# A change to a kernel

A Trainium2 kernel in Tile for eight cores. Each change is traced through the code before it is run; then its result is given, and at the end why.

## The inputs

From the reference program:

~~~python
kernel_name = 'mk_flamingo_gated_d1_seqx_r4_88210a'
~~~

The reference program's inputs, by name, type and shape, before any split over the cores:

~~~text
x: bfloat16 [4, 512, 512]
ctx_1024: bfloat16 [4, 512, 256]
g_xattn: bfloat16 [1]
g_ffn: bfloat16 [1]
L0_xattn_in_proj_w: bfloat16 [512, 256]
L0_xattn_conv_w: bfloat16 [512, 4]
L0_xattn_conv_b: bfloat16 [512]
L0_xattn_x_proj_w: bfloat16 [48, 512]
L0_xattn_dt_proj_w: bfloat16 [512, 16]
L0_xattn_dt_proj_b: bfloat16 [512]
L0_xattn_A_log: bfloat16 [512, 16]
L0_xattn_D: bfloat16 [512]
L0_ffn_gate_w: bfloat16 [8, 512]
L0_ffn_wd: bfloat16 [8, 128, 512]
L0_ffn_bd: bfloat16 [8, 128]
L0_ffn_wu: bfloat16 [8, 512, 128]
L0_ffn_bu: bfloat16 [8, 512]
L0_ffn_ws_d: bfloat16 [128, 512]
L0_ffn_bs_d: bfloat16 [128]
L0_ffn_ws_u: bfloat16 [512, 128]
L0_ffn_bs_u: bfloat16 [512]
~~~

## The kernel

This version passes the check below.

~~~python
import concourse.bass as bass
from concourse import mybir
from concourse.masks import make_identity
from concourse.libnrt import (
    PhysicalAddress,
    get_dma_mask_from_physical,
    logical_to_physical_core_id,
    TRN2_NUM_CORES_PER_NODE as NODE,
)
from concourse.kernels.custom_comms.operand import DstId, remote_transfer
AF = mybir.ActivationFunctionType
ALU = mybir.AluOpType
f32 = mybir.dt.float32
bf = mybir.dt.bfloat16
POOL = mybir.EngineType.Pool
P = 128
L = 512
NS = 16
TC = 256
NCH = L // TC
NB = TC // P
GRP = 4
def input_shard_spec():
    return {
        "x": (("core_a", "core_b"), None, None),
        "ctx_1024": (("core_a", "core_b"), None, None),
        "L0_xattn_dt_proj_w": ("hbm", None),
        "L0_xattn_dt_proj_b": ("hbm",),
        "L0_xattn_A_log": ("hbm", None),
        "L0_xattn_D": ("hbm",),
    }
def _engines(src, dst, want, taken=0):
    free = get_dma_mask_from_physical(src, dst) & ~taken
    es = [e for e in range(16) if free >> e & 1][:want]
    assert len(es) == want
    return sum(1 << e for e in es)
def kernel(tc, ins, outs):
    nc = tc.nc
    out = outs[0]
    x, ctx = ins["x"], ins["ctx_1024"]
    V, S, G, T = nc.vector, nc.scalar, nc.gpsimd, nc.tensor
    groups = [list(range(8))]
    pid = nc.sync.partition_id()
    par = pid % 2
    own = par * 256
    oth = 256 - own
    pidall = pid
    pids = nc.scalar.partition_id()
    pars = pids % 2
    owns = pars * 256
    oths = 256 - owns
    from contextlib import ExitStack
    with ExitStack() as es:
        cst = es.enter_context(tc.sbuf_pool(name="cst", bufs=1))
        wk = es.enter_context(tc.sbuf_pool(name="wk", bufs=2))
        hp = es.enter_context(tc.sbuf_pool(name="hp", bufs=12))
        atp = es.enter_context(tc.sbuf_pool(name="atp", bufs=32))
        hcp = es.enter_context(tc.sbuf_pool(name="hcp", bufs=4))
        psB = es.enter_context(tc.psum_pool(name="psB", bufs=3))
        psY = es.enter_context(tc.psum_pool(name="psY", bufs=2))
        psF = es.enter_context(tc.psum_pool(name="psF", bufs=3))
        def ftile(shape, dtype=f32):
            return psF.tile(shape, dtype, name="f", tag="f")
        def btile(shape, dtype=f32):
            return psB.tile(shape, dtype, name="pb", tag="pb")
        wz = cst.tile([P, 512], bf, name="wz")
        V.memset(wz[:], 0.0)
        ident = cst.tile([P, P], bf, name="ident")
        make_identity(nc, ident[:])
        identf = cst.tile([P, P], f32, name="identf")
        G.tensor_copy(out=identf[:], in_=ident[:])
        mhalf = cst.tile([P, 1], f32, name="mhalf")
        G.memset(mhalf[:], -0.5)
        ebase = cst.tile([P, 2, NS], f32, name="ebase")
        G.memset(ebase[:], 2.718281828459045)
        onesf = cst.tile([P, P], f32, name="onesf")
        G.memset(onesf[:], 1.0)
        W = ins["L0_xattn_in_proj_w"]
        CW = ins["L0_xattn_conv_w"]
        CB = ins["L0_xattn_conv_b"]
        XP = ins["L0_xattn_x_proj_w"]
        ctxT = cst.tile([P, 2, L], bf, name="ctxT")
        nc.sync.dma_start_transpose(out=ctxT[:], in_=ctx[0])
        WTs = []
        for i, o in enumerate((own, oth)):
            w_ = cst.tile([P, 2, 256], bf, name=f"WT{i}")
            nc.sync.dma_start_transpose(out=w_[:], in_=W[bass.ds(o, 256), :])
            WTs.append(w_)
        xp = cst.tile([48, 2, 256], bf, name="xp")
        cws, cbs = [], []
        for i, o in enumerate((owns, oths)):
            cw = cst.tile([P, 2, 4], bf, name=f"cw{i}")
            nc.scalar.dma_start(out=cw[:], in_=CW[bass.ds(o, 256), :].rearrange("(a p) k -> p a k", p=P))
            cws.append(cw)
        dtw = cst.tile([P, 2, 16], bf, name="dtw")
        nc.scalar.dma_start(out=dtw[:], in_=ins["L0_xattn_dt_proj_w"][:].rearrange("(a p) r -> p a r", p=P))
        for i, o in enumerate((owns, oths)):
            nc.scalar.dma_start(out=xp[:, i, :], in_=XP[:, bass.ds(o, 256)])
        for i, o in enumerate((owns, oths)):
            cb = cst.tile([P, 2], bf, name=f"cb{i}")
            nc.scalar.dma_start(out=cb[:], in_=CB[bass.ds(o, 256)].rearrange("(a p) -> p a", p=P))
            cbs.append(cb)
        gts = cst.tile([P, 2], bf, name="gts")
        alog = cst.tile([P, 2, NS], bf, name="alog")
        nc.gpsimd.dma_start(out=alog[:], in_=ins["L0_xattn_A_log"][:].rearrange("(a p) n -> p a n", p=P))
        dtb = cst.tile([P, 2], bf, name="dtb")
        nc.gpsimd.dma_start(out=dtb[:], in_=ins["L0_xattn_dt_proj_b"][:].rearrange("(a p) -> p a", p=P))
        nc.gpsimd.dma_start(out=gts[:, 0:1], in_=ins["g_xattn"][:].unsqueeze(0).to_broadcast([P, 1]))
        nc.gpsimd.dma_start(out=gts[:, 1:2], in_=ins["g_ffn"][:].unsqueeze(0).to_broadcast([P, 1]))
        dsk = cst.tile([P, 2], bf, name="dsk")
        nc.gpsimd.dma_start(out=dsk[:], in_=ins["L0_xattn_D"][:].rearrange("(a p) -> p a", p=P))
        xz = cst.tile([P, 2, 512], bf, name="xz")
        nc.scalar.dma_start(out=xz[:], in_=x[0, bass.ds(owns, 256), :].rearrange("(a p) l -> p a l", p=P))
        wdT = cst.tile([P, 4, 1152], bf, name="wdT")
        wuT = cst.tile([P, 1, 4608], bf, name="wuT")
        nc.sync.dma_start_transpose(out=wdT[:, :, 0:1024], in_=ins["L0_ffn_wd"][:].rearrange("e b d -> (e b) d"))
        nc.sync.dma_start_transpose(out=wdT[:, :, 1024:1152], in_=ins["L0_ffn_ws_d"][:])
        warm = psY.tile([P, 512], f32, name="py")
        def warmup(k):
            for _ in range(k):
                T.matmul(warm[:], wz[:, 0:P], wz[:], start=True, stop=True)
        warmup(14)
        cdg = []
        for a in range(4):
            cd_ = cst.tile([P, 4, P], bf, name=f"cdg{a}")
            eng = V if a < 2 else G
            eng.tensor_tensor(
                out=cd_[:],
                in0=ident[:].unsqueeze(1).to_broadcast([P, 4, P]),
                in1=cws[a // 2][:, a % 2, :].unsqueeze(2).to_broadcast([P, 4, P]),
                op=ALU.mult,
            )
            cdg.append(cd_)
        cbf = cst.tile([P, 4], f32, name="cbf")
        for i in range(2):
            V.tensor_copy(out=cbf[:, 2 * i : 2 * i + 2], in_=cbs[i][:])
        dtbf = cst.tile([P, 2], f32, name="dtbf")
        G.tensor_copy(out=dtbf[:], in_=dtb[:])
        nA = cst.tile([P, 2, NS], f32, name="nA")
        G.tensor_tensor(out=nA[:], in0=ebase[:], in1=alog[:], op=ALU.pow)
        G.tensor_scalar(out=nA[:], in0=nA[:], scalar1=-1.0, scalar2=None, op0=ALU.mult)
        tg = cst.tile([P, 2], f32, name="tg")
        ddiag = cst.tile([P, 2, P], bf, name="ddiag")
        G.tensor_tensor(
            out=ddiag[:],
            in0=ident[:].unsqueeze(1).to_broadcast([P, 2, P]),
            in1=dsk[:].unsqueeze(2).to_broadcast([P, 2, P]),
            op=ALU.mult,
        )
        dtwT = cst.tile([16, 256], bf, name="dtwT")
        pw = ftile([16, 256], bf)
        for a in range(2):
            T.transpose(pw[:, a * P : (a + 1) * P], dtw[:, a, :], ident[:])
        V.tensor_copy(out=dtwT[:], in_=pw[:])
        xpT = cst.tile([P, 4, 48], bf, name="xpT")
        px = ftile([P, 4, 48], bf)
        for a in range(4):
            T.transpose(px[:, a, :], xp[:, a // 2, (a % 2) * P : (a % 2 + 1) * P], ident[0:48, 0:48])
        V.tensor_copy(out=xpT[:], in_=px[:])
        WdT = cst.tile([P, 4, 256], bf, name="WdT")
        for i in range(2):
            pv = ftile([P, 2, 256])
            for a in range(2):
                T.matmul(pv[:, a, :], xp[0:16, i, a * P : (a + 1) * P], dtwT[:], start=True, stop=True)
            S.copy(out=WdT[:, 2 * i : 2 * i + 2, :], in_=pv[:])
        def ln_stats(src, tagn):
            st = wk.tile([P, 6], f32, name="st", tag=tagn + "s")
            V.bn_stats(out=st[:], in_=src)
            mv = wk.tile([P, 2], f32, name="mv", tag=tagn + "m")
            V.bn_aggr(out=mv[:], in_=st[:])
            ve = wk.tile([P, 1], f32, name="ve", tag=tagn + "e")
            V.tensor_scalar(out=ve[:], in0=mv[:, 1:2], scalar1=1e-5, scalar2=None, op0=ALU.add)
            rs = wk.tile([P, 1], f32, name="rs", tag=tagn + "r")
            G.tensor_tensor(out=rs[:], in0=ve[:], in1=mhalf[:], op=ALU.pow)
            nb = wk.tile([P, 1], f32, name="nb", tag=tagn + "n")
            V.scalar_tensor_tensor(out=nb[:], in0=mv[:, 0:1], scalar=-1.0, in1=rs[:], op0=ALU.mult, op1=ALU.mult)
            return rs, nb, mv
        xs = []
        for a in range(4):
            xs_ = cst.tile([P, 4 + L], bf, name=f"xs{a}")
            G.memset(xs_[:, 0:4], 0.0)
            xs.append(xs_)
        u = [cst.tile([P, L], bf, name=f"u{a}") for a in range(4)]
        S.activation(out=tg[:], in_=gts[:], func=AF.Tanh)
        def in_proj(a):
            pp = ftile([P, L])
            for k in range(2):
                T.matmul(pp[:], WTs[a // 2][:, k, (a % 2) * P : (a % 2 + 1) * P], ctxT[:, k, :], start=(k == 0), stop=(k == 1))
            V.tensor_copy(out=xs[a][:, 4:], in_=pp[:])
        def conv(a):
            pc = ftile([P, L])
            for k in range(4):
                T.matmul(pc[:], cdg[a][:, k, :], xs[a][:, 1 + k : 1 + k + L], start=(k == 0), stop=(k == 3))
            S.activation(out=u[a][:], in_=pc[:], func=AF.Silu, bias=cbf[:, a : a + 1])
        pd = [btile([P, L]) for _ in range(2)]
        pC = btile([16, L])
        def proj(k):
            for a in range(2):
                T.matmul(pd[a][:], WdT[:, k, a * P : (a + 1) * P], u[k][:], start=(k == 0), stop=(k == 3))
            T.matmul(pC[:], xpT[:, k, 32:48], u[k][:], start=(k == 0), stop=(k == 3))
        in_proj(0)
        in_proj(1)
        conv(0)
        in_proj(2)
        conv(1)
        proj(0)
        in_proj(3)
        conv(2)
        proj(1)
        conv(3)
        proj(2)
        sz = cst.tile([P, 2, 512], bf, name="sz")
        for a in range(2):
            rs, nb, _ = ln_stats(xz[:, a, :], "z")
            S.activation(out=sz[:, a, :], in_=xz[:, a, :], func=AF.Silu, scale=rs[:, 0:1], bias=nb[:, 0:1])
        proj(3)
        delta = [cst.tile([P, L], f32, name=f"delta{a}") for a in range(2)]
        du = [cst.tile([P, L], bf, name=f"du{a}") for a in range(2)]
        duT = [cst.tile([P, L // P, P], bf, name=f"duT{a}") for a in range(2)]
        for a in range(2):
            S.activation(out=delta[a][:], in_=pd[a][:], func=AF.Softplus, bias=dtbf[:, a : a + 1])
        cs = cst.tile([16, L], bf, name="cs")
        V.tensor_copy(out=cs[:], in_=pC[:])
        cd = nc.dram_tensor("cd", [NS, L], bf, kind="Internal")
        nc.sync.dma_start(out=cd[:], in_=cs[:])
        Cb = [[cst.tile([P, GRP, TC], bf, name=f"Cb{c}{g}") for g in range(NS // GRP)] for c in range(NCH)]
        def cload(c, g):
            nc.sync.dma_start(
                out=Cb[c][g][:],
                in_=cd[g * GRP : (g + 1) * GRP, c * TC : (c + 1) * TC].unsqueeze(0).to_broadcast([P, GRP, TC]),
            )
        for g in range(NS // GRP):
            cload(0, g)
        bt = cst.tile([P, L // P, NS, 2], bf, name="bt")
        pB = ftile([P, L // P, NS])
        for tb in range(L // P):
            for k in range(4):
                T.matmul(pB[:, tb, :], u[k][:, tb * P : (tb + 1) * P], xpT[:, k, 16:32], start=(k == 0), stop=(k == 3))
        V.tensor_copy(out=bt[:], in_=pB[:].unsqueeze(3).to_broadcast([P, L // P, NS, 2]))
        dgB = [[cst.tile([P, GRP, P], bf, name=f"dgB{tb}{g}") for g in range(NS // GRP)] for tb in range(L // P)]
        def mk_dgB(tb, g):
            V.tensor_tensor(
                out=dgB[tb][g][:].rearrange("p n (q r) -> p n q r", r=2),
                in0=ident[:].rearrange("p (q r) -> p q r", r=2).unsqueeze(1).to_broadcast([P, GRP, 64, 2]),
                in1=bt[:, tb, g * GRP : (g + 1) * GRP].unsqueeze(2).to_broadcast([P, GRP, 64, 2]),
                op=ALU.mult,
            )
        for j in range(NB):
            mk_dgB(j, 0)
        for a in range(2):
            V.tensor_tensor(out=du[a][:], in0=delta[a][:], in1=u[a][:], op=ALU.mult)
            pq = ftile([P, L // P, P], bf)
            for tb in range(L // P):
                T.transpose(pq[:, tb, :], du[a][:, tb * P : (tb + 1) * P], ident[:])
            (V.tensor_copy if a == 0 else S.copy)(out=duT[a][:], in_=pq[:])
        nc.sync.dma_start_transpose(out=wuT[:, :, 0:4096], in_=ins["L0_ffn_wu"][:].rearrange("e d b -> (e d) b"))
        nc.sync.dma_start_transpose(out=wuT[:, :, 4096:4608], in_=ins["L0_ffn_ws_u"][:])
        for g in range(NS // GRP):
            cload(1, g)
        xr = cst.tile([P, NCH, 512], bf, name="xr")
        nc.sync.dma_start(
            out=xr[:],
            in_=x[0].rearrange("(c h t) d -> h t c d", c=NCH, h=2)[bass.ds(par, 1)].squeeze(0),
        )
        gw = cst.tile([8, 512], bf, name="gw")
        nc.gpsimd.dma_start(out=gw[:], in_=ins["L0_ffn_gate_w"][:])
        bd9 = cst.tile([9, P], bf, name="bd9")
        nc.gpsimd.dma_start(out=bd9[0:8, :], in_=ins["L0_ffn_bd"][:])
        nc.gpsimd.dma_start(out=bd9[8:9, :], in_=ins["L0_ffn_bs_d"][:].unsqueeze(0))
        bu9 = cst.tile([9, 512], bf, name="bu9")
        nc.gpsimd.dma_start(out=bu9[0:8, :], in_=ins["L0_ffn_bu"][:])
        nc.gpsimd.dma_start(out=bu9[8:9, :], in_=ins["L0_ffn_bs_u"][:].unsqueeze(0))
        sel = cst.tile([9, 9, P], bf, name="sel")
        G.tensor_copy(out=sel[:], in_=ident[0:9, 0:9].unsqueeze(2).to_broadcast([9, 9, P]))
        szT = cst.tile([P, 4, 256], bf, name="szT")
        gwT = cst.tile([P, 4, 8], f32, name="gwT")
        S8 = cst.tile([P, 8], f32, name="S8")
        def late_setup():
            for tb in range(4):
                pz = ftile([P, 256], bf)
                for a in range(2):
                    T.transpose(pz[:, a * P : (a + 1) * P], sz[:, a, tb * P : (tb + 1) * P], ident[:])
                S.activation(out=szT[:, tb, :], in_=pz[:], func=AF.Copy, scale=tg[:, 0:1])
            pg = ftile([P, 4, 8], bf)
            for k in range(4):
                T.transpose(pg[:, k, :], gw[:, k * P : (k + 1) * P], ident[0:8, 0:8])
            S.copy(out=gwT[:], in_=pg[:])
            ps8 = ftile([P, 8])
            for k in range(4):
                T.matmul(ps8[:], onesf[:], gwT[:, k, :], start=(k == 0), stop=(k == 3))
            S.copy(out=S8[:], in_=ps8[:])
        hprev = [[None] * (NS // GRP) for _ in range(2)]
        pys = {}
        def ssm_start(c):
            py = psY.tile([P, NB, 256], f32, name="py")
            pys[c] = py
            for a in range(2):
                for j in range(NB):
                    tb = c * NB + j
                    T.matmul(
                        py[:, j, a * P : (a + 1) * P],
                        u[a][:, tb * P : (tb + 1) * P],
                        ddiag[:, a, :],
                        start=(a == 0 and j == 0),
                        stop=False,
                    )
        def ssm(c, a, g):
            py = pys[c]
            ts = slice(c * TC, (c + 1) * TC)
            fin = a == 1 and g == NS // GRP - 1
            h = hp.tile([P, GRP, TC], bf, name="h")
            hc = hcp.tile([P, GRP, TC], bf, name="hc")
            def reduce(i0, n):
                for i in range(i0, i0 + n):
                    for j in range(NB):
                        T.matmul(
                            py[:, j, a * P : (a + 1) * P],
                            hc[:, i, j * P : (j + 1) * P],
                            ident[:],
                            start=False,
                            stop=(fin and i == GRP - 1 and j == NB - 1),
                        )
            for q in range(GRP // 2):
                n0 = 2 * q
                pb = btile([P, 2, TC])
                for j in range(NB):
                    tb = c * NB + j
                    T.matmul(
                        pb[:, :, j * P : (j + 1) * P],
                        duT[a][:, tb, :],
                        dgB[tb][g][:, n0 : n0 + 2, :],
                        start=True,
                        stop=True,
                    )
                for i in range(n0, n0 + 2):
                    n = g * GRP + i
                    at = atp.tile([P, TC], f32, name="at")
                    S.activation(out=at[:], in_=delta[a][:, ts], func=AF.Exp, scale=nA[:, a, n : n + 1])
                    init = 0.0 if c == 0 else hprev[a][g][:, i, TC - 1 : TC]
                    V.tensor_tensor_scan(
                        out=h[:, i, :],
                        data0=at[:],
                        data1=pb[:, i - n0, :],
                        initial=init,
                        op0=ALU.mult,
                        op1=ALU.add,
                    )
                    if fin:
                        V.tensor_tensor(out=hc[:, i, :], in0=h[:, i, :], in1=Cb[c][g][:, i, :], op=ALU.mult)
                        reduce(i, 1)
            if not fin:
                G.tensor_tensor(out=hc[:], in0=h[:], in1=Cb[c][g][:], op=ALU.mult)
                reduce(0, GRP)
            hprev[a][g] = h
        def gate_y(c):
            yg = wk.tile([P, NB, 256], bf, name="yg")
            V.tensor_tensor(out=yg[:], in0=pys[c][:], in1=szT[:, c * NB : (c + 1) * NB, :], op=ALU.mult)
            return yg
        def exchange(c, yg):
            rx, sem = rxs[c], cc.sems[c]
            if True:
                for arm in tc.SwitchCoreId([POOL], n=4 * NODE):
                    me = arm.logical % 8
                    first = arm.logical - me
                    base = me - me % 2
                    tr, taken = [], 0
                    for j in range(2):
                        ph = logical_to_physical_core_id(first + base + j, arm.node_id_4, trn_type="TRN2")
                        pa = PhysicalAddress.from_phys(ph)
                        m = _engines(arm.pa.phys, ph, 8, taken)
                        taken |= m
                        tr.append(
                            remote_transfer(
                                dst_ids=[DstId(rid=pa.rid, pnc=pa.pnc)],
                                dma_engine_mask=m,
                                remote_sem=sem.sem,
                                src=yg[:, j, :],
                                dst=rx[:, (me % 2) * 256 : (me % 2 + 1) * 256],
                            )
                        )
                    cc.remote_dma_fused(tr)
                cc.wait_inc(sem, 16, acquire=[rx[:]])
            return rx
        def ffn(c, rx, alloc, early):
            x2 = wk.tile([P, 512], f32, name="x2")
            V.tensor_tensor(out=x2[:], in0=xr[:, c, :], in1=rx[:], op=ALU.add)
            phs = {}
            def bias(grp):
                n = 4 if grp < 2 else 1
                ph = alloc([P, n, P])
                T.matmul(ph[:], bd9[:], sel[:, grp * 4 : grp * 4 + n, :], start=True, stop=False)
                phs[grp] = ph
            if early:
                for grp in range(3):
                    bias(grp)
            rs, nb, mv = ln_stats(x2[:], "f")
            xn = wk.tile([P, 512], bf, name="xn")
            S.activation(out=xn[:, 0:256], in_=x2[:, 0:256], func=AF.Identity, scale=rs[:, 0:1], bias=nb[:, 0:1])
            V.tensor_scalar(out=xn[:, 256:512], in0=x2[:, 256:512], scalar1=rs[:, 0:1], scalar2=nb[:, 0:1], op0=ALU.mult, op1=ALU.add)
            pf = ftile([P, 4, P])
            for k in range(4):
                T.transpose(pf[:, k, :], x2[:, k * P : (k + 1) * P], identf[:])
            x2T = wk.tile([P, 4, P], f32, name="x2T")
            S.copy(out=x2T[:], in_=pf[:])
            pT = ftile([P, 4, P], bf)
            for k in range(4):
                T.transpose(pT[:, k, :], xn[:, k * P : (k + 1) * P], ident[:])
            xnT = wk.tile([P, 4, P], bf, name="xnT")
            V.tensor_copy(out=xnT[:], in_=pT[:])
            def down(grp):
                if not early:
                    bias(grp)
                ph = phs[grp]
                for i, e in enumerate(range(grp * 4, min(grp * 4 + 4, 9))):
                    for k in range(4):
                        T.matmul(ph[:, i, :], wdT[:, k, e * P : (e + 1) * P], xnT[:, k, :], start=False, stop=(k == 3 and e in (3, 7, 8)))
            down(0)
            plg = ftile([P, 8])
            for k in range(4):
                T.matmul(plg[:], x2T[:, k, :], gwT[:, k, :], start=(k == 0), stop=(k == 3))
            down(1)
            nm = wk.tile([P, 1], f32, name="nm")
            V.tensor_scalar(out=nm[:], in0=mv[:, 0:1], scalar1=-1.0, scalar2=None, op0=ALU.mult)
            lg = wk.tile([P, 8], f32, name="lg")
            V.scalar_tensor_tensor(out=lg[:], in0=S8[:], scalar=nm[:, 0:1], in1=plg[:], op0=ALU.mult, op1=ALU.add)
            m8 = wk.tile([P, 8], f32, name="m8")
            V.max(out=m8[:], in_=lg[:])
            hb = wk.tile([P, 1], f32, name="hb")
            V.tensor_scalar(out=hb[:], in0=m8[:, 0:1], scalar1=m8[:, 1:2], scalar2=-0.5, op0=ALU.add, op1=ALU.mult)
            lc = wk.tile([P, 8], f32, name="lc")
            V.tensor_scalar(out=lc[:], in0=lg[:], scalar1=hb[:, 0:1], scalar2=rs[:, 0:1], op0=ALU.add, op1=ALU.mult)
            tnh = wk.tile([P, 8], f32, name="tnh")
            S.activation(out=tnh[:], in_=lc[:], func=AF.Tanh)
            V.tensor_scalar(out=tnh[:], in0=tnh[:], scalar1=1.0, scalar2=0.5, op0=ALU.add, op1=ALU.mult)
            cmb = wk.tile([P, 9], bf, name="cmb")
            G.memset(cmb[:, 8:9], 1.0)
            V.scalar_tensor_tensor(out=cmb[:, 0:8], in0=lg[:], scalar=m8[:, 1:2], in1=tnh[:], op0=ALU.is_ge, op1=ALU.mult)
            ges = []
            for grp in (0, 1):
                ge = wk.tile([P, 4, P], bf, name=f"ge{grp}")
                S.activation(out=ge[:], in_=phs[grp][:], func=AF.Gelu)
                ges.append(ge)
            down(2)
            pcT = ftile([9, P], bf)
            T.transpose(pcT[:], cmb[:], ident[:])
            cT = wk.tile([9, P], bf, name="cT")
            V.tensor_copy(out=cT[:], in_=pcT[:])
            hT = [wk.tile([P, 4 if grp < 2 else 1, P], bf, name=f"hT{grp}") for grp in range(3)]
            pbcs = []
            for grp in range(2):
                pbc = ftile([P, 4, P])
                for i in range(4):
                    T.matmul(pbc[:, i, :], sel[:, grp * 4 + i, :], cT[:], start=True, stop=True)
                pbcs.append(pbc)
            for grp in (0, 1):
                V.tensor_tensor(out=hT[grp][:], in0=ges[grp][:], in1=pbcs[grp][:], op=ALU.mult)
            S.activation(out=hT[2][:], in_=phs[2][:], func=AF.Gelu)
            po = ftile([P, 512])
            T.matmul(po[:], cT[:], bu9[:], start=True, stop=False)
            for e in (8, 0, 1, 2, 3, 4, 5, 6, 7):
                T.matmul(po[:], hT[e // 4][:, e % 4, :], wuT[:, 0, e * 512 : (e + 1) * 512], start=False, stop=(e == 7))
            fo = wk.tile([P, 512], bf, name="fo")
            V.scalar_tensor_tensor(out=fo[:], in0=po[:], scalar=tg[:, 1:2], in1=x2[:], op0=ALU.mult, op1=ALU.add)
            return fo
        def gather(c, fo):
            R, sem = Rs[c], cc.sems[NCH + c]
            if True:
                for arm in tc.SwitchCoreId([POOL], n=4 * NODE):
                    me = arm.logical % 8
                    first = arm.logical - me
                    ph = logical_to_physical_core_id(first, arm.node_id_4, trn_type="TRN2")
                    pa = PhysicalAddress.from_phys(ph)
                    cc.remote_dma_fused(
                        [
                            remote_transfer(
                                dst_ids=[DstId(rid=pa.rid, pnc=pa.pnc)],
                                dma_engine_mask=_engines(arm.pa.phys, ph, 8),
                                remote_sem=sem.sem,
                                src=fo[:],
                                dst=R[:, me, :],
                            )
                        ]
                    )
                    if me == 0:
                        cc.wait_inc(sem, 64, acquire=[R[:]])
            with tc.If(pidall == 0):
                ov = out.rearrange("b (c h t) d -> c h t b d", c=NCH, h=2)
                rv = R[:].rearrange("p (b h) d -> h p b d", h=2)
                for hh in range(2):
                    nc.sync.dma_start(out=ov[c, hh], in_=rv[hh])
        rxs = [cst.tile([P, 512], bf, name=f"rx{c}") for c in range(NCH)]
        Rs = [cst.tile([P, 8, 512], bf, name=f"R{c}") for c in range(NCH)]
        cc = es.enter_context(
            tc.collective(replica_groups=groups, shared_outs=[t[:] for t in rxs + Rs], sems=2 * NCH)
        )
        NG = NS // GRP
        order = [(a, g) for a in range(2) for g in range(NG)]
        ssm_start(0)
        for a, g in order:
            ssm(0, a, g)
            if a == 0 and g + 1 < NG:
                for j in range(NB):
                    mk_dgB(j, g + 1)
            if a == 0 and g == 1:
                late_setup()
            if a == 1:
                for j in range(NB):
                    mk_dgB(NB + j, g)
        yg = gate_y(0)
        ssm_start(1)
        ssm(1, 0, 0)
        rx = exchange(0, yg)
        ssm(1, 0, 1)
        ssm(1, 0, 2)
        ssm(1, 0, 3)
        fo0 = ffn(0, rx, ftile, False)
        for g in range(NG):
            ssm(1, 1, g)
        yg = gate_y(1)
        rx = exchange(1, yg)
        gather(0, fo0)
        fo1 = ffn(1, rx, btile, True)
        gather(1, fo1)
~~~

## The check

Each version is built for the chip and then run in the instruction-level simulator with its race detector on. The run must end, and the outputs must be finite and agree with the reference within bounds. A version can fail by a data race, a semaphore race, a deadlock, NaN or inf, wrong values, a read of memory that it has not written, or a refusal by the build. The simulator fills memory that was never written with NaN and refuses most reads of bytes that still belong to an earlier tile. Tile gives a tile its slot at its first write; tiles of one tag take their slots in the order in which the code first writes them, while other ready work may be reordered; a deadlock over slots is found when the kernel is built.

## Change 1, to the kernel above

~~~diff
--- before.py
+++ after.py
@@ -53,12 +53,13 @@
     with ExitStack() as es:
         cst = es.enter_context(tc.sbuf_pool(name="cst", bufs=1))
         wk = es.enter_context(tc.sbuf_pool(name="wk", bufs=2))
-        hp = es.enter_context(tc.sbuf_pool(name="hp", bufs=12))
-        atp = es.enter_context(tc.sbuf_pool(name="atp", bufs=32))
-        hcp = es.enter_context(tc.sbuf_pool(name="hcp", bufs=4))
+        hp = es.enter_context(tc.sbuf_pool(name="hp", bufs=11))
+        atp = es.enter_context(tc.sbuf_pool(name="atp", bufs=20))
+        hcp = es.enter_context(tc.sbuf_pool(name="hcp", bufs=6))
         psB = es.enter_context(tc.psum_pool(name="psB", bufs=3))
         psY = es.enter_context(tc.psum_pool(name="psY", bufs=2))
         psF = es.enter_context(tc.psum_pool(name="psF", bufs=3))
+        es.enter_context(tc.manual_schedule())
         def ftile(shape, dtype=f32):
             return psF.tile(shape, dtype, name="f", tag="f")
         def btile(shape, dtype=f32):
@@ -67,14 +68,13 @@
         V.memset(wz[:], 0.0)
         ident = cst.tile([P, P], bf, name="ident")
         make_identity(nc, ident[:])
-        identf = cst.tile([P, P], f32, name="identf")
-        G.tensor_copy(out=identf[:], in_=ident[:])
+        xs = []
+        for a in range(4):
+            xs_ = cst.tile([P, 4 + L], bf, name=f"xs{a}")
+            G.memset(xs_[:, 0:4], 0.0)
+            xs.append(xs_)
         mhalf = cst.tile([P, 1], f32, name="mhalf")
         G.memset(mhalf[:], -0.5)
-        ebase = cst.tile([P, 2, NS], f32, name="ebase")
-        G.memset(ebase[:], 2.718281828459045)
-        onesf = cst.tile([P, P], f32, name="onesf")
-        G.memset(onesf[:], 1.0)
         W = ins["L0_xattn_in_proj_w"]
         CW = ins["L0_xattn_conv_w"]
         CB = ins["L0_xattn_conv_b"]
@@ -86,16 +86,16 @@
             w_ = cst.tile([P, 2, 256], bf, name=f"WT{i}")
             nc.sync.dma_start_transpose(out=w_[:], in_=W[bass.ds(o, 256), :])
             WTs.append(w_)
+        dtw = cst.tile([P, 2, 16], bf, name="dtw")
+        nc.scalar.dma_start(out=dtw[:], in_=ins["L0_xattn_dt_proj_w"][:].rearrange("(a p) r -> p a r", p=P))
         xp = cst.tile([48, 2, 256], bf, name="xp")
+        for i, o in enumerate((owns, oths)):
+            nc.scalar.dma_start(out=xp[:, i, :], in_=XP[:, bass.ds(o, 256)])
         cws, cbs = [], []
         for i, o in enumerate((owns, oths)):
             cw = cst.tile([P, 2, 4], bf, name=f"cw{i}")
             nc.scalar.dma_start(out=cw[:], in_=CW[bass.ds(o, 256), :].rearrange("(a p) k -> p a k", p=P))
             cws.append(cw)
-        dtw = cst.tile([P, 2, 16], bf, name="dtw")
-        nc.scalar.dma_start(out=dtw[:], in_=ins["L0_xattn_dt_proj_w"][:].rearrange("(a p) r -> p a r", p=P))
-        for i, o in enumerate((owns, oths)):
-            nc.scalar.dma_start(out=xp[:, i, :], in_=XP[:, bass.ds(o, 256)])
         for i, o in enumerate((owns, oths)):
             cb = cst.tile([P, 2], bf, name=f"cb{i}")
             nc.scalar.dma_start(out=cb[:], in_=CB[bass.ds(o, 256)].rearrange("(a p) -> p a", p=P))
@@ -110,7 +110,7 @@
         dsk = cst.tile([P, 2], bf, name="dsk")
         nc.gpsimd.dma_start(out=dsk[:], in_=ins["L0_xattn_D"][:].rearrange("(a p) -> p a", p=P))
         xz = cst.tile([P, 2, 512], bf, name="xz")
-        nc.scalar.dma_start(out=xz[:], in_=x[0, bass.ds(owns, 256), :].rearrange("(a p) l -> p a l", p=P))
+        nc.sync.dma_start(out=xz[:], in_=x[0, bass.ds(own, 256), :].rearrange("(a p) l -> p a l", p=P))
         wdT = cst.tile([P, 4, 1152], bf, name="wdT")
         wuT = cst.tile([P, 1, 4608], bf, name="wuT")
         nc.sync.dma_start_transpose(out=wdT[:, :, 0:1024], in_=ins["L0_ffn_wd"][:].rearrange("e b d -> (e b) d"))
@@ -119,7 +119,21 @@
         def warmup(k):
             for _ in range(k):
                 T.matmul(warm[:], wz[:, 0:P], wz[:], start=True, stop=True)
-        warmup(14)
+        warmup(10)
+        aexp = cst.tile([P, 2, NS], f32, name="aexp")
+        S.activation(out=aexp[:], in_=alog[:], func=AF.Exp)
+        nA = cst.tile([P, 2, NS], f32, name="nA")
+        junk = cst.tile([P, 2], f32, name="junk")
+        S.activation(out=junk[:], in_=wz[:, 0:2], func=AF.Silu)
+        dtwT = cst.tile([16, 256], bf, name="dtwT")
+        pw = ftile([16, 256], bf)
+        for a in range(2):
+            T.transpose(pw[:, a * P : (a + 1) * P], dtw[:, a, :], ident[:])
+        V.tensor_copy(out=dtwT[:], in_=pw[:])
+        xpT = cst.tile([P, 4, 48], bf, name="xpT")
+        px = ftile([P, 4, 48], bf)
+        for a in range(4):
+            T.transpose(px[:, a, :], xp[:, a // 2, (a % 2) * P : (a % 2 + 1) * P], ident[0:48, 0:48])
         cdg = []
         for a in range(4):
             cd_ = cst.tile([P, 4, P], bf, name=f"cdg{a}")
@@ -131,15 +145,9 @@
                 op=ALU.mult,
             )
             cdg.append(cd_)
-        cbf = cst.tile([P, 4], f32, name="cbf")
-        for i in range(2):
-            V.tensor_copy(out=cbf[:, 2 * i : 2 * i + 2], in_=cbs[i][:])
         dtbf = cst.tile([P, 2], f32, name="dtbf")
         G.tensor_copy(out=dtbf[:], in_=dtb[:])
-        nA = cst.tile([P, 2, NS], f32, name="nA")
-        G.tensor_tensor(out=nA[:], in0=ebase[:], in1=alog[:], op=ALU.pow)
-        G.tensor_scalar(out=nA[:], in0=nA[:], scalar1=-1.0, scalar2=None, op0=ALU.mult)
-        tg = cst.tile([P, 2], f32, name="tg")
+        G.tensor_scalar(out=nA[:], in0=aexp[:], scalar1=-1.0, scalar2=None, op0=ALU.mult)
         ddiag = cst.tile([P, 2, P], bf, name="ddiag")
         G.tensor_tensor(
             out=ddiag[:],
@@ -147,18 +155,13 @@
             in1=dsk[:].unsqueeze(2).to_broadcast([P, 2, P]),
             op=ALU.mult,
         )
-        dtwT = cst.tile([16, 256], bf, name="dtwT")
-        pw = ftile([16, 256], bf)
-        for a in range(2):
-            T.transpose(pw[:, a * P : (a + 1) * P], dtw[:, a, :], ident[:])
-        V.tensor_copy(out=dtwT[:], in_=pw[:])
-        xpT = cst.tile([P, 4, 48], bf, name="xpT")
-        px = ftile([P, 4, 48], bf)
-        for a in range(4):
-            T.transpose(px[:, a, :], xp[:, a // 2, (a % 2) * P : (a % 2 + 1) * P], ident[0:48, 0:48])
+        cbf = cst.tile([P, 4], f32, name="cbf")
+        for i in range(2):
+            G.tensor_copy(out=cbf[:, 2 * i : 2 * i + 2], in_=cbs[i][:])
         V.tensor_copy(out=xpT[:], in_=px[:])
+        tg = cst.tile([P, 2], f32, name="tg")
         WdT = cst.tile([P, 4, 256], bf, name="WdT")
-        for i in range(2):
+        def wprod(i):
             pv = ftile([P, 2, 256])
             for a in range(2):
                 T.matmul(pv[:, a, :], xp[0:16, i, a * P : (a + 1) * P], dtwT[:], start=True, stop=True)
@@ -175,13 +178,7 @@
             nb = wk.tile([P, 1], f32, name="nb", tag=tagn + "n")
             V.scalar_tensor_tensor(out=nb[:], in0=mv[:, 0:1], scalar=-1.0, in1=rs[:], op0=ALU.mult, op1=ALU.mult)
             return rs, nb, mv
-        xs = []
-        for a in range(4):
-            xs_ = cst.tile([P, 4 + L], bf, name=f"xs{a}")
-            G.memset(xs_[:, 0:4], 0.0)
-            xs.append(xs_)
         u = [cst.tile([P, L], bf, name=f"u{a}") for a in range(4)]
-        S.activation(out=tg[:], in_=gts[:], func=AF.Tanh)
         def in_proj(a):
             pp = ftile([P, L])
             for k in range(2):
@@ -198,21 +195,31 @@
             for a in range(2):
                 T.matmul(pd[a][:], WdT[:, k, a * P : (a + 1) * P], u[k][:], start=(k == 0), stop=(k == 3))
             T.matmul(pC[:], xpT[:, k, 32:48], u[k][:], start=(k == 0), stop=(k == 3))
+        sz = cst.tile([P, 2, 512], bf, name="sz")
+        zst = []
+        def zstat(a):
+            zst.append(ln_stats(xz[:, a, :], "z"))
+        def zsilu(a):
+            rs, nb, _ = zst[a]
+            S.activation(out=sz[:, a, :], in_=xz[:, a, :], func=AF.Silu, scale=rs[:, 0:1], bias=nb[:, 0:1])
         in_proj(0)
         in_proj(1)
+        wprod(0)
+        wprod(1)
         conv(0)
         in_proj(2)
         conv(1)
         proj(0)
         in_proj(3)
+        S.activation(out=tg[:], in_=gts[:], func=AF.Tanh)
+        zstat(0)
+        zstat(1)
         conv(2)
+        zsilu(0)
         proj(1)
         conv(3)
         proj(2)
-        sz = cst.tile([P, 2, 512], bf, name="sz")
-        for a in range(2):
-            rs, nb, _ = ln_stats(xz[:, a, :], "z")
-            S.activation(out=sz[:, a, :], in_=xz[:, a, :], func=AF.Silu, scale=rs[:, 0:1], bias=nb[:, 0:1])
+        zsilu(1)
         proj(3)
         delta = [cst.tile([P, L], f32, name=f"delta{a}") for a in range(2)]
         du = [cst.tile([P, L], bf, name=f"du{a}") for a in range(2)]
@@ -247,12 +254,13 @@
             )
         for j in range(NB):
             mk_dgB(j, 0)
-        for a in range(2):
+        def mk_du(a):
             V.tensor_tensor(out=du[a][:], in0=delta[a][:], in1=u[a][:], op=ALU.mult)
             pq = ftile([P, L // P, P], bf)
             for tb in range(L // P):
                 T.transpose(pq[:, tb, :], du[a][:, tb * P : (tb + 1) * P], ident[:])
             (V.tensor_copy if a == 0 else S.copy)(out=duT[a][:], in_=pq[:])
+        mk_du(0)
         nc.sync.dma_start_transpose(out=wuT[:, :, 0:4096], in_=ins["L0_ffn_wu"][:].rearrange("e d b -> (e d) b"))
         nc.sync.dma_start_transpose(out=wuT[:, :, 4096:4608], in_=ins["L0_ffn_ws_u"][:])
         for g in range(NS // GRP):
@@ -270,6 +278,10 @@
         bu9 = cst.tile([9, 512], bf, name="bu9")
         nc.gpsimd.dma_start(out=bu9[0:8, :], in_=ins["L0_ffn_bu"][:])
         nc.gpsimd.dma_start(out=bu9[8:9, :], in_=ins["L0_ffn_bs_u"][:].unsqueeze(0))
+        identf = cst.tile([P, P], f32, name="identf")
+        G.tensor_copy(out=identf[:], in_=ident[:])
+        onesf = cst.tile([P, P], f32, name="onesf")
+        G.memset(onesf[:], 1.0)
         sel = cst.tile([9, 9, P], bf, name="sel")
         G.tensor_copy(out=sel[:], in_=ident[0:9, 0:9].unsqueeze(2).to_broadcast([9, 9, P]))
         szT = cst.tile([P, 4, 256], bf, name="szT")
@@ -304,54 +316,73 @@
                         start=(a == 0 and j == 0),
                         stop=False,
                     )
-        def ssm(c, a, g):
-            py = pys[c]
-            ts = slice(c * TC, (c + 1) * TC)
+        units = [(c, a, g) for c in range(NCH) for a in range(2) for g in range(NS // GRP)]
+        NPAIR = 2 * len(units)
+        pbs, hs, hcs = {}, {}, {}
+        def bmm(k):
+            if k >= NPAIR:
+                return
+            c, a, g = units[k // 2]
+            n0 = 2 * (k % 2)
+            pb = btile([P, 2, TC])
+            for j in range(NB):
+                tb = c * NB + j
+                T.matmul(
+                    pb[:, :, j * P : (j + 1) * P],
+                    duT[a][:, tb, :],
+                    dgB[tb][g][:, n0 : n0 + 2, :],
+                    start=True,
+                    stop=True,
+                )
+            pbs[k] = pb
+        ats = {}
+        def exps(k):
+            if k >= NPAIR:
+                return
+            c, a, g = units[k // 2]
+            for i in range(2):
+                n = g * GRP + 2 * (k % 2) + i
+                at = atp.tile([P, TC], f32, name="at")
+                S.activation(
+                    out=at[:], in_=delta[a][:, c * TC : (c + 1) * TC], func=AF.Exp, scale=nA[:, a, n : n + 1]
+                )
+                ats[k, i] = at
+        def scans(k):
+            c, a, g = units[k // 2]
+            if k % 2 == 0:
+                hs[c, a, g] = hp.tile([P, GRP, TC], bf, name="h")
+                hcs[c, a, g] = hcp.tile([P, GRP, TC], bf, name="hc")
+            h = hs[c, a, g]
+            for i in range(2):
+                m = 2 * (k % 2) + i
+                V.tensor_tensor_scan(
+                    out=h[:, m, :],
+                    data0=ats[k, i][:],
+                    data1=pbs[k][:, i, :],
+                    initial=0.0 if c == 0 else hs[0, a, g][:, m, TC - 1 : TC],
+                    op0=ALU.mult,
+                    op1=ALU.add,
+                )
+        def cmul(eng, k, i0, n):
+            c, a, g = units[k]
+            eng.tensor_tensor(
+                out=hcs[c, a, g][:, i0 : i0 + n, :],
+                in0=hs[c, a, g][:, i0 : i0 + n, :],
+                in1=Cb[c][g][:, i0 : i0 + n, :],
+                op=ALU.mult,
+            )
+        def reduce(k, i0=0, n=GRP):
+            c, a, g = units[k]
             fin = a == 1 and g == NS // GRP - 1
-            h = hp.tile([P, GRP, TC], bf, name="h")
-            hc = hcp.tile([P, GRP, TC], bf, name="hc")
-            def reduce(i0, n):
-                for i in range(i0, i0 + n):
-                    for j in range(NB):
-                        T.matmul(
-                            py[:, j, a * P : (a + 1) * P],
-                            hc[:, i, j * P : (j + 1) * P],
-                            ident[:],
-                            start=False,
-                            stop=(fin and i == GRP - 1 and j == NB - 1),
-                        )
-            for q in range(GRP // 2):
-                n0 = 2 * q
-                pb = btile([P, 2, TC])
+            for i in range(i0, i0 + n):
                 for j in range(NB):
-                    tb = c * NB + j
                     T.matmul(
-                        pb[:, :, j * P : (j + 1) * P],
-                        duT[a][:, tb, :],
-                        dgB[tb][g][:, n0 : n0 + 2, :],
-                        start=True,
-                        stop=True,
+                        pys[c][:, j, a * P : (a + 1) * P],
+                        hcs[c, a, g][:, i, j * P : (j + 1) * P],
+                        ident[:],
+                        start=False,
+                        stop=(fin and i == GRP - 1 and j == NB - 1),
                     )
-                for i in range(n0, n0 + 2):
-                    n = g * GRP + i
-                    at = atp.tile([P, TC], f32, name="at")
-                    S.activation(out=at[:], in_=delta[a][:, ts], func=AF.Exp, scale=nA[:, a, n : n + 1])
-                    init = 0.0 if c == 0 else hprev[a][g][:, i, TC - 1 : TC]
-                    V.tensor_tensor_scan(
-                        out=h[:, i, :],
-                        data0=at[:],
-                        data1=pb[:, i - n0, :],
-                        initial=init,
-                        op0=ALU.mult,
-                        op1=ALU.add,
-                    )
-                    if fin:
-                        V.tensor_tensor(out=hc[:, i, :], in0=h[:, i, :], in1=Cb[c][g][:, i, :], op=ALU.mult)
-                        reduce(i, 1)
-            if not fin:
-                G.tensor_tensor(out=hc[:], in0=h[:], in1=Cb[c][g][:], op=ALU.mult)
-                reduce(0, GRP)
-            hprev[a][g] = h
         def gate_y(c):
             yg = wk.tile([P, NB, 256], bf, name="yg")
             V.tensor_tensor(out=yg[:], in0=pys[c][:], in1=szT[:, c * NB : (c + 1) * NB, :], op=ALU.mult)
@@ -381,7 +412,7 @@
                     cc.remote_dma_fused(tr)
                 cc.wait_inc(sem, 16, acquire=[rx[:]])
             return rx
-        def ffn(c, rx, alloc, early):
+        def ffn(c, rx, alloc, early, res):
             x2 = wk.tile([P, 512], f32, name="x2")
             V.tensor_tensor(out=x2[:], in0=xr[:, c, :], in1=rx[:], op=ALU.add)
             phs = {}
@@ -393,7 +424,9 @@
             if early:
                 for grp in range(3):
                     bias(grp)
+            yield
             rs, nb, mv = ln_stats(x2[:], "f")
+            yield
             xn = wk.tile([P, 512], bf, name="xn")
             S.activation(out=xn[:, 0:256], in_=x2[:, 0:256], func=AF.Identity, scale=rs[:, 0:1], bias=nb[:, 0:1])
             V.tensor_scalar(out=xn[:, 256:512], in0=x2[:, 256:512], scalar1=rs[:, 0:1], scalar2=nb[:, 0:1], op0=ALU.mult, op1=ALU.add)
@@ -402,11 +435,13 @@
                 T.transpose(pf[:, k, :], x2[:, k * P : (k + 1) * P], identf[:])
             x2T = wk.tile([P, 4, P], f32, name="x2T")
             S.copy(out=x2T[:], in_=pf[:])
+            yield
             pT = ftile([P, 4, P], bf)
             for k in range(4):
                 T.transpose(pT[:, k, :], xn[:, k * P : (k + 1) * P], ident[:])
             xnT = wk.tile([P, 4, P], bf, name="xnT")
             V.tensor_copy(out=xnT[:], in_=pT[:])
+            yield
             def down(grp):
                 if not early:
                     bias(grp)
@@ -419,6 +454,7 @@
             for k in range(4):
                 T.matmul(plg[:], x2T[:, k, :], gwT[:, k, :], start=(k == 0), stop=(k == 3))
             down(1)
+            yield
             nm = wk.tile([P, 1], f32, name="nm")
             V.tensor_scalar(out=nm[:], in0=mv[:, 0:1], scalar1=-1.0, scalar2=None, op0=ALU.mult)
             lg = wk.tile([P, 8], f32, name="lg")
@@ -435,17 +471,20 @@
             cmb = wk.tile([P, 9], bf, name="cmb")
             G.memset(cmb[:, 8:9], 1.0)
             V.scalar_tensor_tensor(out=cmb[:, 0:8], in0=lg[:], scalar=m8[:, 1:2], in1=tnh[:], op0=ALU.is_ge, op1=ALU.mult)
+            yield
             ges = []
             for grp in (0, 1):
                 ge = wk.tile([P, 4, P], bf, name=f"ge{grp}")
                 S.activation(out=ge[:], in_=phs[grp][:], func=AF.Gelu)
                 ges.append(ge)
             down(2)
+            yield
             pcT = ftile([9, P], bf)
             T.transpose(pcT[:], cmb[:], ident[:])
             cT = wk.tile([9, P], bf, name="cT")
             V.tensor_copy(out=cT[:], in_=pcT[:])
             hT = [wk.tile([P, 4 if grp < 2 else 1, P], bf, name=f"hT{grp}") for grp in range(3)]
+            yield
             pbcs = []
             for grp in range(2):
                 pbc = ftile([P, 4, P])
@@ -454,14 +493,16 @@
                 pbcs.append(pbc)
             for grp in (0, 1):
                 V.tensor_tensor(out=hT[grp][:], in0=ges[grp][:], in1=pbcs[grp][:], op=ALU.mult)
+            yield
             S.activation(out=hT[2][:], in_=phs[2][:], func=AF.Gelu)
             po = ftile([P, 512])
             T.matmul(po[:], cT[:], bu9[:], start=True, stop=False)
             for e in (8, 0, 1, 2, 3, 4, 5, 6, 7):
                 T.matmul(po[:], hT[e // 4][:, e % 4, :], wuT[:, 0, e * 512 : (e + 1) * 512], start=False, stop=(e == 7))
+            yield
             fo = wk.tile([P, 512], bf, name="fo")
             V.scalar_tensor_tensor(out=fo[:], in0=po[:], scalar=tg[:, 1:2], in1=x2[:], op0=ALU.mult, op1=ALU.add)
-            return fo
+            res.append(fo)
         def gather(c, fo):
             R, sem = Rs[c], cc.sems[NCH + c]
             if True:
@@ -481,8 +522,11 @@
                             )
                         ]
                     )
-                    if me == 0:
-                        cc.wait_inc(sem, 64, acquire=[R[:]])
+        def collect(c):
+            R, sem = Rs[c], cc.sems[NCH + c]
+            for arm in tc.SwitchCoreId([POOL], n=4 * NODE):
+                if arm.logical % 8 == 0:
+                    cc.wait_inc(sem, 64, acquire=[R[:]])
             with tc.If(pidall == 0):
                 ov = out.rearrange("b (c h t) d -> c h t b d", c=NCH, h=2)
                 rv = R[:].rearrange("p (b h) d -> h p b d", h=2)
@@ -494,30 +538,65 @@
             tc.collective(replica_groups=groups, shared_outs=[t[:] for t in rxs + Rs], sems=2 * NCH)
         )
         NG = NS // GRP
-        order = [(a, g) for a in range(2) for g in range(NG)]
+        HALF = NPAIR // 2
+        EA = 4
+        LAG = 4
+        for k in range(EA):
+            exps(k)
         ssm_start(0)
-        for a, g in order:
-            ssm(0, a, g)
-            if a == 0 and g + 1 < NG:
+        for j in range(NB):
+            mk_dgB(j, 1)
+        bmm(0)
+        bmm(1)
+        res0 = []
+        f0 = None
+        for k in range(NPAIR):
+            exps(k + EA)
+            bmm(k + 2)
+            scans(k)
+            u_ = k // 2
+            if k == 1:
+                mk_du(1)
+            if k == 8:
+                late_setup()
+            if k in (1, 3):
                 for j in range(NB):
-                    mk_dgB(j, g + 1)
-            if a == 0 and g == 1:
-                late_setup()
-            if a == 1:
+                    mk_dgB(j, u_ + 2)
+            elif k in (9, 11, 13, 15):
                 for j in range(NB):
-                    mk_dgB(NB + j, g)
-        yg = gate_y(0)
-        ssm_start(1)
-        ssm(1, 0, 0)
-        rx = exchange(0, yg)
-        ssm(1, 0, 1)
-        ssm(1, 0, 2)
-        ssm(1, 0, 3)
-        fo0 = ffn(0, rx, ftile, False)
-        for g in range(NG):
-            ssm(1, 1, g)
+                    mk_dgB(NB + j, u_ - 4)
+            if k % 2 == 1 and k < NPAIR - 1:
+                cmul(G, u_, 0, GRP)
+            r = k - LAG
+            if r >= 0 and r % 2 == 1:
+                reduce(r // 2)
+            if k == HALF + 4:
+                yg = gate_y(0)
+                rx = exchange(0, yg)
+            if k == HALF:
+                ssm_start(1)
+            if k == HALF + 6:
+                f0 = ffn(0, rx, ftile, False, res0)
+            if f0 is not None and k < NPAIR - 1:
+                next(f0, None)
+        for r in range(NPAIR - LAG, NPAIR):
+            if r % 2 == 1 and r < NPAIR - 1:
+                reduce(r // 2)
+        for i in range(GRP):
+            cmul(V, len(units) - 1, i, 1)
+            reduce(len(units) - 1, i, 1)
         yg = gate_y(1)
         rx = exchange(1, yg)
-        gather(0, fo0)
-        fo1 = ffn(1, rx, btile, True)
-        gather(1, fo1)
+        for _ in f0:
+            pass
+        gather(0, res0[0])
+        res1 = []
+        f1 = ffn(1, rx, btile, True, res1)
+        next(f1)
+        next(f1)
+        next(f1)
+        collect(0)
+        for _ in f1:
+            pass
+        gather(1, res1[0])
+        collect(1)
~~~

### Trace

1. Hunks in order.
 - Pools: `hp` 12→11, `atp` 32→20, `hcp` 4→6; `tc.manual_schedule()` entered, so printed order becomes issue order.
 - Setup: `xs` memsets earlier; `identf`, `onesf` later; `ebase` gone; `dtw`, `xp` loads before `cws`; `xz` load to sync with `own`; warmup 14→10.
 - `aexp` by Exp on Scalar, then `nA`; `junk`; `pw`/`px` transposes earlier; `cbf` copies on Pool; `wprod(i)` a function; `tg` Tanh later; `zstat`/`zsilu` split.
 - `mk_du(a)`: a=0 at once, a=1 in the loop.
 - `ssm` split into `bmm`, `exps`, `scans`, `cmul`, `reduce` over 32 pairs of 16 units.
 - `ffn` becomes a generator with ten yields; `gather` loses its wait, `collect` takes it with the output DMA.
 - New main loop and tail.

2. Moved setup names. `nA` needs `aexp`, which needs `alog`; the DMA, Exp and negation stand in that order, all before `exps(0)`. `aexp` and `nA` are f32 [P,2,16] in SBUF, legal for Scalar and Pool. `cbf` on Pool reads the SBUF tiles `cbs`, written by scalar DMAs, and precedes the first `conv`. `tg` is written by Tanh after `in_proj(3)`; first read is in `late_setup` at k=8. `identf` and `onesf` are written before `late_setup` and `ffn` are called. `own` comes from `nc.sync.partition_id()`, matching the queue that now loads `xz`. All have writers first.

3. psF in setup (three slots). `pw` is copied out at once; `px` stays live until `V.tensor_copy(out=xpT[:], in_=px[:])`, which precedes `in_proj(0)`. Then `pp`, `pp`, `pv`, `pv`, `pc` are each copied out in the function that fills them. No more than two are awaiting a reader when the next is written. The z statistics create two tiles per tag in `wk` with `bufs=2`; both live until `zsilu(1)`, and no third of those tags is made. No stall that depends on later code.

4. Are the `dgB` tiles written before `bmm` reads them? `bmm(k + 2)` stands before the mk_dgB calls of step k.
 - Pairs 0,1 (g=0): `mk_dgB(j, 0)` during setup.
 - Pairs 2,3 (g=1), issued at k=0,1: `mk_dgB(j, 1)` before the loop.
 - Pair 4 (g=2), issued at k=2: made at k=1, where `u_ + 2` = 2.
 - Pair 6 (g=3), issued at k=4: made at k=3, `u_ + 2` = 3.
 - Pair 8 (a=1) at k=6 needs `duT[1]`: `mk_du(1)` ran at k=1.
 - Pair 16 (c=1, g=0) at k=14: `mk_dgB(NB + j, u_ - 4)` at k=9 gives g=0; 11, 13, 15 give 1, 2, 3; pair 22 is issued at k=20.
 Every read follows its write.

5. psB (three slots). `pd[0]`, `pd[1]`, `pC` are read by Softplus and the `cs` copy before `bmm(0)`. At step k pairs k, k+1 are live and k+2 takes the slot freed by `scans(k-1)`, already issued. Three suffices exactly. The last `bmm` is pair 31 at k=29; later calls return early. `ffn(1)` then takes three bias tiles after all scans. No wait points forward.

6. `atp`: EA=4, so step k holds pairs k to k+4, ten tiles of 20. `hcp`: a unit u is written at k=2u+1 and reduced at k=2u+5, so three or so of six live.
 `hp`: could 11 be too few? Units 0–7 keep their last columns for c=1. Units 8, 9, 10 take the last three slots. Unit 11 starts at k=22, and unit 0's last column was read at k=16,17, its `cmul` done at k=1. Unit 15 at k=30 needs a fifth freed tile; unit 4's last read is unit 12's scan at k=24,25. Enough.

7. Sums in `py`. `ssm_start(0)` has one `start=True` on its first matmul; the Trainium skill's PSUM page says that clears the bank's bits, so the other three regions overwrite and later reduces add. Reduces: k=5 gives r=1, unit 0; k=19 gives r=15, unit 7. `gate_y(0)` at k=20 follows. `ssm_start(1)` at k=16 takes the slot that `warm` held, whose last use was warmup; unit 8 is reduced at k=21. At k=31, r=27 reduces unit 13; the tail loop reduces 14 from r=29 and skips 31; unit 15 goes in four `cmul(V, ...)`/`reduce` steps. Pool's `cmul` excludes k=31. Each unit counts once.

8. `ffn(0)` starts at k=22 and advances nine times (k=22..30), reaching the yield after the `hT` products; `for _ in f0` finishes it. `rx` is bound as an argument at creation, so the later rebinding does no harm. psF: `pf`, `pT` are copied out; `ph0`, `plg`, `ph1` fill three slots; `plg` ends at `lg`, `ph0`/`ph1` at their Gelu, all before `down(2)`. Then `ph2`, `pcT` (copied out), `pbc0`, `pbc1`: at `pbc1` the live ones are `ph2` and `pbc0`. Could `pbc1` be made to wait for `ph2`? Even then the Gelu of `phs[2]` on Scalar needs nothing from `pbc1`. `po` follows freed ones.

9. Cross-core waits under fixed order. Pool sends for exchange(0) at k=20 before its `wait_inc`; the partner's send needs nothing that this core does after its own send. Vector's `x2` at k=22 waits for that. Exchange(1) likewise. `gather(0)` sends on all cores with no wait; core 0's `collect(0)` waits for 64 = 8×8 on `sems[2]`, and each sender reaches `gather(0)` without needing core 0 to pass `collect(0)`, since core 0's exchange(1) send lies before it. `gather(1)` uses `sems[3]` and `Rs[1]`, so its increments cannot meet the earlier wait. The output DMA still follows `acquire=[R[:]]` in `collect`.

10. Slot reuse under remote reads: `yg` and `fo` each have two tiles in `wk` with two slots, so no third write overtakes a sending DMA. Space falls: 12 KiB and 2 KiB freed, 4 KiB added.

11. Weighing. The riskiest new access is the hand-ordered `bmm(k + 2)` read of `dgB`, closed by `if k in (1, 3)` and `elif k in (9, 11, 13, 15)` with the pre-loop `mk_dgB(j, 1)`; next is the wait split into `collect`, closed by its own semaphore per chunk. Traced order leaves no forward wait and no missing writer. What remains is the builder's handling of `manual_schedule` around core switches, not printed. The forecast is a pass.

Verdict before the run: it passes the check (chance of passing: 80 in 100).

### Result

The version passed the check.

## Why change 1 passed

A near version read memory that it had not written, or went out of bounds:

~~~text
concourse.bass_interp.WorkerFailure: Worker process crashed during simulation: 1 (exit code 1), 2 (exit code 1), 3 (exit code 1), 4 (exit code 1), 5 (exit code 1), 6 (exit code 1), 7 (exit code 1), 8 (exit code 1)
Worker 1 raised RuntimeError: Attempt to read data for sbuf tensor dgB01_355 (id: 75) accessed memory that's uninitialized
(The other workers' errors are in this exception's `raised`, and on stderr.)
~~~

From that version to this one:

~~~diff
--- before.py
+++ after.py
@@ -545,4 +545,6 @@
             exps(k)
         ssm_start(0)
+        for j in range(NB):
+            mk_dgB(j, 1)
         bmm(0)
         bmm(1)
@@ -558,11 +560,10 @@
             if k == 8:
                 late_setup()
-            if k % 2 == 0:
-                if k < 6:
-                    for j in range(NB):
-                        mk_dgB(j, u_ + 1)
-                elif 8 <= k < 16:
-                    for j in range(NB):
-                        mk_dgB(NB + j, u_ - 4)
+            if k in (1, 3):
+                for j in range(NB):
+                    mk_dgB(j, u_ + 2)
+            elif k in (9, 11, 13, 15):
+                for j in range(NB):
+                    mk_dgB(NB + j, u_ - 4)
             if k % 2 == 1 and k < NPAIR - 1:
                 cmul(G, u_, 0, GRP)
~~~

The easiest place to break is `bmm(k + 2)`. It stands before the `mk_dgB` calls of its own step, so each `dgB` group must be made in an earlier step or before the loop. Pairs 2 and 3 need g=1 at k=0 and 1: the pre-loop `mk_dgB(j, 1)` supplies it. Pairs 4 and 6 need g=2 and 3 at k=2 and 4: `if k in (1, 3)` with `u_ + 2` makes them at k=1 and 3.

The near version lacked the pre-loop call and made g=1, 2, 3 at k=0, 2, 4 through `mk_dgB(j, u_ + 1)`, after that step's `bmm`. So at k=0 `bmm(2)` reads `dgB[0][1]` before any writer is issued. The message names `dgB01_355`, which is tb=0, g=1, and calls it uninitialized. Groups 2 and 3 were late in the same way (not run: the crash comes first). The c=1 groups were early enough in both versions: pair 16 is issued at k=14, with g=0 made at k=8 there and at k=9 here.

The rule comes from the message: a matmul's read of a tile before the first write is refused. The code fixes the order: nothing evidently moved the later write ahead of that read.

On a chip. No chip run of this version is shown, and a pass in the simulator leaves that open.

The trace in hindsight. The forecast was right. Step 4 decided it: it paired every `bmm` read with the `mk_dgB` call before it, and its counts hold when redone. The psB, `atp`, `hp`, reduce, yield and byte counts in steps 5 to 8 and 10 also recount correctly.

Step 9 is false in "core 0's `collect(0)` waits for 64": `cc.wait_inc` by default executes nothing and holds no engine. The sync DMAs that read `R[:]` wait for that count, and since the `tc.If` follows the join, the largest arm total, 64, applies. Its verdict of no cycle stands.

Step 3 overstates lifetimes in "both live until `zsilu(1)`": of the first z tiles, `rs` and `nb` are last read by `zsilu(0)`, the others before it. They end earlier than stated, so the count of two tiles per tag still holds.

Step 11 left open how the builder treats `manual_schedule` around core switches; the pass settles that for this version in the checker only.

To carry over. When a loop is rewritten with a fixed order and a lookahead such as `bmm(k + 2)`, list for each first use the step that issues the read and the step that issues the write. A producer placed after the read in the same step is too late.
